# First version of a four-layer graph residual-norm kernel in raw Bass: panel sweeps over the adjacency, layer norms between them, and a rank-decayed final product

A Trainium2 kernel in raw Bass, reviewed for correctness before it was run.

## The reference

~~~python
import numpy as np
import jax
import jax.numpy as jnp
def _softmax(x, axis=-1):
    return jax.nn.softmax(x, axis=axis)
def _gelu(x):
    return jax.nn.gelu(x, approximate=True)
def _silu(x):
    return jax.nn.silu(x)
def _sigmoid(x):
    return jax.nn.sigmoid(x)
def _layernorm(x, axis=-1, eps=1e-05):
    m = jnp.mean(x, axis=axis, keepdims=True)
    v = jnp.var(x, axis=axis, keepdims=True)
    return (x - m) / jnp.sqrt(v + eps)
def _scatter_add(tgt, idx, src, axis=0):
    return tgt.at[idx].add(src)
def _segment_sum(src, seg, n):
    return jax.ops.segment_sum(src, seg, n)
kernel_name = 'mk_adj_resnorm_d4_adj_r2_9ef2d0'
def setup_inputs(seed: int=0):
    np.random.seed(seed)
    _w = jnp.asarray
    def _rec_inputs():
        import jax
        import jax.numpy as jnp
        _gk = jax.random.key(seed)
        x = 0.0001732 + 1 * jax.random.normal(jax.random.fold_in(_gk, 1), (5120, 64), jnp.float32)
        _a = jax.random.bernoulli(jax.random.fold_in(_gk, 2), 0.003125, (5120, 5120))
        _af = _a.astype(jnp.float32)
        _af = _af * jax.random.uniform(jax.random.fold_in(_gk, 3), (5120, 5120), jnp.float32, 0.05, 0.02)
        adj = _af
        return (x, adj)
    x, adj = _rec_inputs()
    def _L0_gnn_setup():
        import jax, jax.numpy as jnp
        import numpy as np
        N_USERS = 2048
        N_ITEMS = 3072
        EMB = 64
        LN_EPS = 1e-05
        key = jax.random.key(seed)
        ks = jax.random.split(key, 10)
        N = N_USERS + N_ITEMS
        ego = jax.random.normal(ks[0], (N, EMB), jnp.float32)
        adj = (jax.random.uniform(ks[1], (N, N), jnp.float32) < 0.01).astype(jnp.float32) * 0.02
        xav = float(np.sqrt(6.0 / (EMB + EMB)))
        W_u = jax.random.uniform(ks[2], (EMB, EMB), jnp.float32, -xav, xav)
        W_i = jax.random.uniform(ks[3], (EMB, EMB), jnp.float32, -xav, xav)
        diag_u = jax.random.uniform(ks[4], (N_USERS,), jnp.float32, 0.99, 1.01)
        diag_i = jax.random.uniform(ks[5], (N_ITEMS,), jnp.float32, 0.99, 1.01)
        par_u = jax.random.uniform(ks[6], (2,), jnp.float32, 0.0, 0.99)
        par_i = jax.random.uniform(ks[7], (2,), jnp.float32, 0.0, 0.99)
        ln_gamma = jnp.ones((EMB,), jnp.float32)
        ln_beta = jnp.zeros((EMB,), jnp.float32)
        return {'ego_embeddings': ego, 'adj': adj, 'W_u': W_u, 'diag_u': diag_u, 'par_u': par_u, 'W_i': W_i, 'diag_i': diag_i, 'par_i': par_i, 'ln_gamma': ln_gamma, 'ln_beta': ln_beta}
    _L0_gnn_all = _L0_gnn_setup()
    _L0_gnn_in = {k: v for k, v in _L0_gnn_all.items() if k in ('W_u', 'diag_u', 'par_u', 'W_i', 'diag_i', 'par_i', 'ln_gamma', 'ln_beta')}
    del _L0_gnn_all
    def _L1_gnn_setup():
        import jax, jax.numpy as jnp
        import numpy as np
        N = 8192
        F_IN = 64
        F_OUT = 64
        key = jax.random.key(seed)
        k1, k2, k3 = jax.random.split(key, 3)
        x = jax.random.normal(k1, (N, F_IN), dtype=jnp.float32)
        adj = jax.random.randint(k2, (N, N), 0, 2).astype(jnp.float32)
        W = jax.random.normal(k3, (F_IN, F_OUT), dtype=jnp.float32) * (1.0 / np.sqrt(F_IN))
        b = jnp.zeros((F_OUT,), dtype=jnp.float32)
        return {'x': x, 'adj': adj, 'W': W, 'b': b}
    _L1_gnn_all = _L1_gnn_setup()
    _L1_gnn_in = {k: v for k, v in _L1_gnn_all.items() if k in ('W', 'b')}
    del _L1_gnn_all
    def _L2_gnn_setup():
        import jax, jax.numpy as jnp
        import numpy as np
        N = 5000
        DIM = 64
        F_CONST = 1.0
        B_CONST = 0.1
        R_CONST = 0.01
        key = jax.random.key(seed)
        k1, k2 = jax.random.split(key)
        t = jnp.zeros((1,), dtype=jnp.float32)
        x = jax.random.uniform(k1, (N, DIM), dtype=jnp.float32)
        A = jax.random.uniform(k2, (N, N), dtype=jnp.float32)
        return {'t': t, 'x': x, 'A': A}
    _L2_gnn_all = _L2_gnn_setup()
    _L2_gnn_in = {k: v for k, v in _L2_gnn_all.items() if k in ('t',)}
    del _L2_gnn_all
    def _L3_gnn_setup():
        import jax, jax.numpy as jnp
        import numpy as np
        N, D_IN, D_OUT = (4096, 64, 64)
        MAX_NEIGH = 100
        DECAY = 0.5
        key = jax.random.key(seed)
        k1, k2, k3, k4 = jax.random.split(key, 4)
        stdv = 1.0 / np.sqrt(D_OUT)
        inputs = {'input': jax.random.normal(k1, (N, D_IN), dtype=jnp.float32), 'adj': jax.random.randint(k2, (N, N), 0, 2).astype(jnp.float32), 'weight': jax.random.uniform(k3, (D_IN, D_OUT), minval=-stdv, maxval=stdv, dtype=jnp.float32), 'bias': jax.random.uniform(k4, (D_OUT,), minval=-stdv, maxval=stdv, dtype=jnp.float32)}
        return inputs
    _L3_gnn_all = _L3_gnn_setup()
    _L3_gnn_in = {k: v for k, v in _L3_gnn_all.items() if k in ('weight', 'bias')}
    del _L3_gnn_all
    return {'x': x, 'adj': adj, 'L0_gnn_W_u': _L0_gnn_in['W_u'], 'L0_gnn_diag_u': _L0_gnn_in['diag_u'], 'L0_gnn_par_u': _L0_gnn_in['par_u'], 'L0_gnn_W_i': _L0_gnn_in['W_i'], 'L0_gnn_diag_i': _L0_gnn_in['diag_i'], 'L0_gnn_par_i': _L0_gnn_in['par_i'], 'L0_gnn_ln_gamma': _L0_gnn_in['ln_gamma'], 'L0_gnn_ln_beta': _L0_gnn_in['ln_beta'], 'L1_gnn_W': _L1_gnn_in['W'], 'L1_gnn_b': _L1_gnn_in['b'], 'L2_gnn_t': _L2_gnn_in['t'], 'L3_gnn_weight': _L3_gnn_in['weight'], 'L3_gnn_bias': _L3_gnn_in['bias']}
def reference(x, adj, L0_gnn_W_u, L0_gnn_diag_u, L0_gnn_par_u, L0_gnn_W_i, L0_gnn_diag_i, L0_gnn_par_i, L0_gnn_ln_gamma, L0_gnn_ln_beta, L1_gnn_W, L1_gnn_b, L2_gnn_t, L3_gnn_weight, L3_gnn_bias):
    import jax
    import jax.numpy as jnp
    def _L0_gnn_ref(ego_embeddings, adj, W_u, diag_u, par_u, W_i, diag_i, par_i, ln_gamma, ln_beta):
        import jax, jax.numpy as jnp
        import numpy as np
        N_USERS = 2048
        N_ITEMS = 3072
        EMB = 64
        LN_EPS = 1e-05
        nu = diag_u.shape[0]
        res = ego_embeddings
        ego_u = ego_embeddings[:nu]
        ego_i = ego_embeddings[nu:]
        u = par_u[0] * par_u[1] * (diag_u[:, None] * ego_u @ W_u) + ego_u
        i = par_i[0] * par_i[1] * (diag_i[:, None] * ego_i @ W_i) + ego_i
        e = jnp.concatenate([u, i], axis=0)
        h = adj @ (adj.T @ e)
        mu = jnp.mean(h, axis=-1, keepdims=True)
        var = jnp.var(h, axis=-1, keepdims=True)
        out = (h - mu) * jax.lax.rsqrt(var + LN_EPS) * ln_gamma + ln_beta + res
        return out
    def _L1_gnn_ref(x, adj, W, b):
        import jax, jax.numpy as jnp
        import numpy as np
        N = 8192
        F_IN = 64
        F_OUT = 64
        deg = adj.sum(axis=0) + 1.0
        dinv = jnp.where(deg > 0, jax.lax.rsqrt(deg), 0.0)
        xw = x @ W
        z = dinv[:, None] * xw
        out = dinv[:, None] * (adj.T @ z + z) + b
        return jax.nn.relu(out)
    def _L2_gnn_ref(t, x, A):
        import jax, jax.numpy as jnp
        import numpy as np
        N = 5000
        DIM = 64
        F_CONST = 1.0
        B_CONST = 0.1
        R_CONST = 0.01
        Ax = A @ x
        outer = R_CONST * jnp.sum(x * Ax, axis=1, keepdims=True)
        return F_CONST - B_CONST * x - outer
    def _L3_gnn_ref(input, adj, weight, bias):
        import jax, jax.numpy as jnp
        import numpy as np
        N, D_IN, D_OUT = (4096, 64, 64)
        MAX_NEIGH = 100
        DECAY = 0.5
        support = input @ weight
        mask = (adj != 0).astype(support.dtype)
        rank = jnp.cumsum(mask, axis=1)
        deg = rank[:, -1:]
        k = jnp.minimum(deg, float(MAX_NEIGH))
        pos = rank - (deg - k)
        w = mask * jnp.where(pos > 0, DECAY ** (k - pos), 0.0)
        out = w @ support + bias
        return out
    x = _layernorm(x + _L0_gnn_ref(x, adj, L0_gnn_W_u, L0_gnn_diag_u, L0_gnn_par_u, L0_gnn_W_i, L0_gnn_diag_i, L0_gnn_par_i, L0_gnn_ln_gamma, L0_gnn_ln_beta), axis=-1)
    x = _layernorm(x + _L1_gnn_ref(x, adj, L1_gnn_W, L1_gnn_b), axis=-1)
    x = _layernorm(x + _L2_gnn_ref(L2_gnn_t, x, adj), axis=-1)
    x = _layernorm(x + _L3_gnn_ref(x, adj, L3_gnn_weight, L3_gnn_bias), axis=-1)
    return x
_drawn_inputs = setup_inputs
def setup_inputs(seed=0):
    import zlib
    import numpy as np
    out = dict(_drawn_inputs(seed))
    spreads = {'L0_gnn_ln_gamma': (1.0, 0.2), 'L0_gnn_ln_beta': (0.0, 0.1), 'L1_gnn_b': (0.0, 0.1)}
    factors = {'L0_gnn_diag_u': 8.0, 'L0_gnn_W_i': 5.56, 'L0_gnn_diag_i': 8.0}
    for name, (base, spread) in spreads.items():
        noise = np.random.default_rng([zlib.crc32(name.encode()), seed]).standard_normal(out[name].shape)
        drawn = base * np.exp(spread * noise) if base else spread * noise
        out[name] = jnp.asarray(drawn.astype(out[name].dtype))
    for name, factor in factors.items():
        out[name] = (out[name] * factor).astype(out[name].dtype)
    return out
~~~

## The kernel

A first version; none has passed the check yet.

The kernel runs all four graph layers on one core. It streams the 5120 × 5120 adjacency in 256-column panels. Sweep 0 computes `adj @ (adj.T @ e)` and also produces the degrees and an fp8 mask saved to DRAM. Sweep 1 feeds layer 1's output panel by panel into layer 2's product.
The last layer builds the weights `0.5 ** (deg - rank)` directly as bf16 exponent bits. It gets them from triangular matmuls over the mask and multiplies them with a support split into three bf16 parts. Five engine programs are hand-synchronised with counting semaphores, and the work between sweeps is pipelined in groups of eight row blocks.

~~~python
from contextlib import ExitStack
import concourse.bass as bass
from concourse import mybir
P = 128
F32 = mybir.dt.float32
BF16 = mybir.dt.bfloat16
I16 = mybir.dt.int16
FP8 = mybir.dt.float8e4
ALU = mybir.AluOpType
ACT = mybir.ActivationFunctionType
AX_X = mybir.AxisListType.X
BANK = 512
LN_EPS = 1e-5
F_CONST, B_CONST, R_CONST = 1.0, 0.1, 0.01
MAX_NEIGH = 100
STEP = 128.0
W_UNIT = 2.0 ** (127 - MAX_NEIGH)
def resnorm_kernel(nc, x, adj, W_u, diag_u, par_u, W_i, diag_i, par_i, gamma, beta, W1, b1, W3, b3, out):
    N, F = x.shape
    K = N // P
    JP = 2
    PW = JP * P
    NP = N // PW
    KU = diag_u.shape[0] // P
    GK = 4
    NG = K // GK
    NS = K // 2
    BACK = 4
    SQRT_SLOT = 8
    P2_SLOT = NS // 2
    NB = 5
    KB = K // NB
    RW = KB * P
    MS = RW // PW
    assert N == NB * 2 * BANK and NS - P2_SLOT == NB * JP and NP % 2 == 0 and NP >= 4 and 2 * F == P
    x_d = x.rearrange("(k p) f -> p k f", p=P)
    out_d = out.rearrange("(k p) f -> p k f", p=P)
    adj_d = adj.rearrange("(k p) c -> p k c", p=P)
    mask_d = nc.dram_tensor("mask_t", [NP, NB, P, JP * RW], FP8, kind="Internal").ap()
    ctx = ExitStack()
    with ctx:
        def sb(name, shape, dt=F32):
            return ctx.enter_context(nc.sbuf_tensor(name, shape, dt))
        def sem(name):
            return ctx.enter_context(nc.semaphore(name))
        xa = sb("xa", [P, K, F])
        xb = sb("xb", [P, K, F])
        ez = sb("ez", [P, K, F])
        at = [sb(f"at{i}", [P, JP, N]) for i in range(2)]
        nat = sb("nat", [P, K, PW])
        mask = nat[:, :, :].rearrange("p k c -> p (k c)").bitcast(FP8).rearrange("p (j r) -> p j r", j=K)
        hT = sb("hT", [P, NB * BANK])
        xT = sb("xT", [P, K // 2, P])
        hg = sb("hg", [P, KB, F])
        hs = sb("hs", [P, KB, F])
        tT = sb("tT", [P, PW])
        tv = [sb(f"tv{i}", [P, JP, F]) for i in range(2)]
        cy = sb("cy", [P, JP, F])
        cc = sb("cc", [P, JP, F])
        s_region = sb("s_region", [P, K * 3 * F], BF16)
        s12 = s_region[:, 0:K * 2 * F].rearrange("p (k c) -> p k c", k=K)
        s3 = s_region[:, K * 2 * F:K * 3 * F].rearrange("p (k c) -> p k c", k=K)
        mstage = [s_region[:, m * JP * RW // 2:(m + 1) * JP * RW // 2].bitcast(FP8) for m in range(NB)]
        wbits = [[sb(f"wbits{c}{i}", [P, BANK], I16) for i in range(2)] for c in range(2)]
        W2 = sb("W2", [P, 4, P])
        ident = sb("ident", [P, P])
        upto = sb("upto", [P, P], BF16)
        rest = sb("rest", [P, P], BF16)
        rows = sb("rows", [P, 4, F])
        par = sb("par", [P, 4])
        dg = sb("dg", [K, P])
        g = sb("g", [P, K])
        degp = sb("degp", [P, K, NB])
        dinv = sb("dinv", [P, K])
        sm = sb("sm", [P, 8, K])
        hacc = ctx.enter_context(nc.psum_tensor("hacc", [P, NB * BANK], F32))
        tacc = ctx.enter_context(nc.psum_tensor("tacc", [P, BANK], F32))
        turn = [ctx.enter_context(nc.psum_tensor(f"turn{i}", [P, BANK], F32)) for i in range(2)]
        in_small = sem("in_small")
        made_zero = sem("made_zero")
        consts = sem("consts")
        nat_in = [sem(f"nat_in{i}") for i in range(NG)]
        mask_in = [sem(f"mask_in{i}") for i in range(NB)]
        mask_out = [sem(f"mask_out{i}") for i in range(NB)]
        out_done = sem("out_done")
        nat_used = [sem(f"nat_used{s}") for s in range(2)]
        tr_done = [sem(f"tr_done{s}") for s in range(2)]
        at_ready = [sem(f"at_ready{s}") for s in range(2)]
        tT_ready = [sem(f"tT_ready{s}") for s in range(2)]
        back_done = [sem(f"back_done{s}") for s in range(2)]
        tv_ready = [sem(f"tv_ready{s}") for s in range(2)]
        p2_done = [sem(f"p2_done{s}") for s in range(2)]
        mask_made = sem("mask_made")
        var_ready = sem("var_ready")
        sd_ready = sem("sd_ready")
        chain = sem("chain")
        hT_ready = [sem(f"hT_ready{s}") for s in range(2)]
        h_back = [sem(f"h_back{s}") for s in range(2)]
        h_read = [sem(f"h_read{s}") for s in range(2)]
        x_ready = [sem(f"x_ready{s}") for s in range(3)]
        xt_done = [sem(f"xt_done{s}") for s in range(3)]
        xT_ready = [sem(f"xT_ready{s}") for s in range(3)]
        xw_done = [sem(f"xw_done{s}") for s in range(3)]
        v_ready = [sem(f"v_ready{s}") for s in range(3)]
        dg_done = sem("dg_done")
        cnt_done = sem("cnt_done")
        w_ready = sem("w_ready")
        w_used = sem("w_used")
        o_done = sem("o_done")
        oT_ready = sem("oT_ready")
        o_back = sem("o_back")
        o_read = sem("o_read")
        y_ready = sem("y_ready")
        NVARS0, NVARS1 = 1 + 2 * NB, NP + NB
        block = ctx.enter_context(nc.Block())
        @block.sync
        def _(sp):
            sp.dma_start(xa[:, :, :], x_d).then_inc(in_small, 16)
            sp.dma_start(dg[0:KU, :], diag_u.rearrange("(k p) -> k p", p=P)).then_inc(in_small, 16)
            sp.dma_start(dg[KU:K, :], diag_i.rearrange("(k p) -> k p", p=P)).then_inc(in_small, 16)
            for i, v in enumerate((par_u, par_i)):
                sp.dma_start(par[:, 2 * i:2 * i + 2], v.rearrange("(a n) -> a n", a=1).broadcast_to([P, 2])).then_inc(in_small, 16)
            for i, v in enumerate((gamma, beta, b1, b3)):
                sp.dma_start(rows[:, i, :], v.rearrange("(a n) -> a n", a=1).broadcast_to([P, F])).then_inc(in_small, 16)
            sp.wait_ge(made_zero, 1)
            for i, w in enumerate((W_u, W_i, W1, W3)):
                for h in range(2):
                    sp.dma_start(W2[h * F:(h + 1) * F, i, h * F:(h + 1) * F], w).then_inc(in_small, 16)
            def load(s, p, grp):
                sp.dma_start(nat[:, GK * grp:GK * (grp + 1), :],
                             adj_d[:, GK * grp:GK * (grp + 1), bass.ds(p * PW, PW)]).then_inc(nat_in[grp], 16)
            def panel_io(s, p, last):
                for m in range(NB):
                    if s == 0:
                        sp.wait_ge(mask_made, p * NB + m + 1)
                        sp.dma_start(mask_d[bass.ds(p, 1), m, :, :].rearrange("a p c -> p (a c)"), mstage[m]).then_inc(mask_out[m], 16)
                    if not last:
                        for grp in (2 * m, 2 * m + 1):
                            sp.wait_ge(nat_used[s], p * NG + grp + 1)
                            load(s, p + 1, grp)
            for s in range(2):
                for grp in range(NG):
                    if s == 1:
                        sp.wait_ge(nat_used[0], (NP - 1) * NG + grp + 1)
                    load(s, 0, grp)
                with sp.Fori(0, NP - 1) as p:
                    panel_io(s, p, False)
                panel_io(s, NP - 1, True)
            def load_mask(r, q):
                lo = NP - 4 * (q + 1)
                sp.dma_start(mask[:, 2 * lo:2 * lo + 8, :].rearrange("p (n j) r -> p n (j r)", j=JP),
                             mask_d[lo:lo + 4, bass.ds(r, 1), :, :].rearrange("n a p c -> p (n a) c")).then_inc(mask_in[q], 16)
            sp.wait_ge(nat_used[1], NP * NG)
            for m in range(NB):
                sp.wait_ge(mask_out[m], 16 * NP)
            for q in range(NB):
                load_mask(0, q)
            with sp.Fori(1, NB) as r:
                for q in range(NB):
                    sp.wait_ge(w_used, (r - 1) * K + 8 * (q + 1))
                    load_mask(r, q)
            with sp.Fori(0, NB) as r:
                sp.wait_ge(y_ready, 2 * r + 2)
                sp.dma_start(out_d[:, bass.ds(r * KB, KB), :], xa[:, bass.ds(r * KB, KB), :]).then_inc(out_done, 16)
            sp.wait_ge(out_done, 16 * NB)
        @block.gpsimd
        def _(pool):
            pool.memset(W2[:, :, :], 0.0).then_inc(made_zero, 1)
            pool.memset(ident[:, :], 0.0).then_inc(consts, 1)
            pool.memset(upto[:, :], -STEP).then_inc(consts, 1)
            pool.memset(rest[:, :], -STEP).then_inc(consts, 1)
            pool.wait_ge(consts, 3)
            pool.affine_select(out=ident[:, :], in_=ident[:, :], compare_op=ALU.not_equal, fill=1.0,
                               base=0, pattern=[[-1, P]], channel_multiplier=1).then_inc(consts, 1)
            pool.affine_select(out=upto[:, :], in_=upto[:, :], compare_op=ALU.is_ge, fill=0.0,
                               base=0, pattern=[[-1, P]], channel_multiplier=1).then_inc(consts, 1)
            pool.affine_select(out=rest[:, :], in_=rest[:, :], compare_op=ALU.is_ge, fill=0.0,
                               base=0, pattern=[[1, P]], channel_multiplier=-1).then_inc(consts, 1)
            pool.wait_ge(consts, 6)
            pool.affine_select(out=upto[:, :], in_=upto[:, :], compare_op=ALU.not_equal, fill=STEP * MAX_NEIGH,
                               base=0, pattern=[[-1, P]], channel_multiplier=1).then_inc(consts, 1)
            pool.affine_select(out=rest[:, :], in_=rest[:, :], compare_op=ALU.not_equal,
                               fill=-STEP * (MAX_NEIGH + 1),
                               base=0, pattern=[[-1, P]], channel_multiplier=1).then_inc(consts, 1)
        @block.tensor
        def _(pe):
            mm = nc.tensor.matmul
            def turned(dst, src):
                return mm(dst, src, ident[0:src.shape[0], 0:src.shape[0]], start=True, stop=True, is_transpose=True)
            def project(n, src, weight_of):
                for b in range(NB):
                    pe.wait_ge(x_ready[n], b + 1)
                    for q in range(KB // 2):
                        k = b * KB + 2 * q
                        last = turned(tacc[:, q * P:(q + 1) * P],
                                      src[:, k:k + 2, :].rearrange("p k f -> p (k f)"))
                    last.then_inc(xt_done[n], 1)
                    pe.wait_ge(xT_ready[n], b + 1)
                    for q in range(KB // 2):
                        last = mm(hacc[:, b * BANK + q * P:b * BANK + (q + 1) * P], xT[:, b * KB // 2 + q, :],
                                  W2[:, weight_of(b * KB), :], start=True, stop=True)
                    last.then_inc(xw_done[n], 1)
            def first_product(s, p, k):
                h = k % 2
                return mm(tacc[h * F:(h + 1) * F, 0:PW], ez[:, k, :], nat[:, k, :],
                          start=(k < 2), stop=(k >= K - 2), skip_group_check=True)
            def second_product(s, p, n, first, last_panel=False):
                c, j = n // JP, n % JP
                for h in range(2):
                    last = mm(hacc[h * F:(h + 1) * F, c * BANK:(c + 1) * BANK], tv[p % 2][:, j, :],
                              at[p % 2][:, j, (2 * c + h) * BANK:(2 * c + h + 1) * BANK],
                              start=(first and j == 0), stop=(last_panel and j == JP - 1), skip_group_check=True)
                if n == NB * JP - 1:
                    last.then_inc(p2_done[s], 1)
            def back(s, p, par_):
                pe.wait_ge(tT_ready[s], p)
                for j in range(JP):
                    last = turned(turn[(par_ + BACK) % 2][:, j * P:(j + 1) * P], tT[:, j * P:(j + 1) * P])
                last.then_inc(back_done[s], 1)
            def panel(s, p, par_, first, second_first):
                for q in range(NS):
                    idx = q + (q >= BACK)
                    if q == BACK and not first:
                        pe.wait_ge(at_ready[s], p * NS + BACK - 2 + 1)
                        back(s, p, par_)
                    if idx == BACK + 2 and not first:
                        pe.wait_ge(tv_ready[s], p)
                    elif idx == BACK + 2:
                        pe.wait_ge(at_ready[s], BACK - 2 + 1)
                    elif not (first and q < 2):
                        prev = p * NS + (q - 2 if q < BACK or q > BACK + 1 else q - 1)
                        pe.wait_ge(at_ready[s], prev + 1)
                    if q % 2 == 0:
                        pe.wait_ge(nat_in[q // 2], 16 * (p + 1 + s * NP))
                    bank = turn[(par_ + idx) % 2]
                    for kk in range(2):
                        for j in range(JP):
                            last = turned(bank[:, j * PW + kk * P:j * PW + (kk + 1) * P],
                                          nat[:, 2 * q + kk, j * P:(j + 1) * P])
                    last.then_inc(tr_done[s], 1)
                    if q == 0 and not first:
                        pe.wait_ge(tT_ready[s], p)
                    for kk in range(2):
                        last = first_product(s, p, 2 * q + kk)
                    if q % 2 == 1:
                        last.then_inc(nat_used[s], 1)
                    if q >= P2_SLOT and not first:
                        second_product(s, (par_ + 1) % 2, q - P2_SLOT, second_first)
            def sweep(s):
                panel(s, 0, 0, True, False)
                panel(s, 1, 1, False, True)
                with pe.Fori(1, NP // 2) as h:
                    panel(s, 2 * h, 0, False, False)
                    panel(s, 2 * h + 1, 1, False, False)
                pe.wait_ge(at_ready[s], NP * NS)
                back(s, NP, 0)
                pe.wait_ge(tv_ready[s], NP)
                for n in range(NB * JP):
                    second_product(s, 1, n, False, True)
                for b in range(NB):
                    pe.wait_ge(hT_ready[s], b + 1)
                    if b >= 2:
                        pe.wait_ge(h_read[s], b - 1)
                    for q in range(4):
                        last = turned(turn[b % 2][:, q * P:(q + 1) * P], hT[:, b * BANK + q * P:b * BANK + (q + 1) * P])
                    last.then_inc(h_back[s], 1)
            pe.wait_ge(in_small, 16 * 17)
            pe.wait_ge(consts, 8)
            turned(tacc[:, 0:K], dg[:, :]).then_inc(dg_done, 1)
            project(0, xa, lambda k: 0 if k < KU else 1)
            pe.wait_ge(v_ready[0], NB)
            sweep(0)
            project(1, xb, lambda k: 2)
            pe.wait_ge(v_ready[1], NB)
            sweep(1)
            project(2, xb, lambda k: 3)
            pe.wait_ge(v_ready[2], NB)
            cnt = [hacc[:, c * BANK:(c + 1) * BANK] for c in range(2)]
            acc = [hacc[:, (2 + c) * BANK:(3 + c) * BANK] for c in range(2)]
            def weigh(r, n):
                j = K - 1 - n
                pe.wait_ge(w_ready, (r * K + n) * 2 + 2)
                for c in range(2):
                    mm(acc[c], s12[:, j, :], wbits[c][n % 2][:, :].bitcast(BF16), start=(n == 0), stop=False,
                       skip_group_check=True)
                for c in range(2):
                    last = mm(acc[c][c * F:(c + 1) * F, :], s3[:, j, :], wbits[c][n % 2][:, :].bitcast(BF16),
                              start=False, stop=(n == K - 1), skip_group_check=True)
                last.then_inc(w_used, 1)
            with pe.Fori(0, NB) as r:
                for n in range(K):
                    j = K - 1 - n
                    if n % 8 == 0:
                        pe.wait_ge(mask_in[n // 8], r * 16 + 16)
                    for c in range(2):
                        mm(cnt[c], upto[:, :], mask[:, j, c * BANK:(c + 1) * BANK], start=(n == 0),
                           stop=False, skip_group_check=True).then_inc(cnt_done, 1)
                    if n > 0:
                        weigh(r, n - 1)
                    if n < K - 1:
                        if n == 0:
                            pe.wait_ge(w_ready, r * K * 2 + 2)
                        for c in range(2):
                            if n > 0:
                                pe.wait_ge(w_ready, (r * K + n) * 2 + c + 1)
                            mm(cnt[c], rest[:, :], mask[:, j, c * BANK:(c + 1) * BANK], start=False,
                               stop=False, skip_group_check=True)
                weigh(r, K - 1)
                for c in range(2):
                    pe.wait_ge(oT_ready, r * 2 + c + 1)
                    for q in range(4):
                        last = turned(turn[c][:, q * P:(q + 1) * P], hT[:, c * BANK + q * P:c * BANK + (q + 1) * P])
                    last.then_inc(o_back, 1)
        @block.scalar
        def _(act):
            copy = ACT.Copy
            def root(i, n):
                act.wait_ge(var_ready, i + 1)
                nc.scalar.activation(sm[:, 3, 0:n], sm[:, 2, 0:n], ACT.Sqrt).then_inc(sd_ready, 1)
            def project(n, b):
                act.wait_ge(xt_done[n], b + 1)
                nc.scalar.activation(xT[:, b * KB // 2:(b + 1) * KB // 2, :].rearrange("p q i -> p (q i)"),
                                     tacc[:, :], copy).then_inc(xT_ready[n], 1)
            def panel(s, p, par_, first, reused):
                for q in range(NS):
                    idx = q + (q >= BACK)
                    if q == 0 and reused and s == 0:
                        act.wait_ge(mask_made, (p - 1) * NB)
                    act.wait_ge(tr_done[s], p * NS + q + 1)
                    nc.scalar.activation(at[par_][:, :, q * PW:(q + 1) * PW],
                                         turn[(par_ + idx) % 2][:, :].rearrange("p (j c) -> p j c", j=JP),
                                         copy).then_inc(at_ready[s], 1)
                    if q == SQRT_SLOT and s == 1 and not first:
                        root(NVARS0 + p - 1, JP)
            for b in range(NB):
                project(0, b)
            for s in range(2):
                if s == 1:
                    act.wait_ge(mask_made, NP * NB)
                panel(s, 0, 0, True, False)
                panel(s, 1, 1, False, False)
                with act.Fori(1, NP // 2) as h:
                    panel(s, 2 * h, 0, False, True)
                    panel(s, 2 * h + 1, 1, False, True)
                if s == 1:
                    root(NVARS0 + NP - 1, JP)
                act.wait_ge(p2_done[s], NP)
                for b in range(NB):
                    nc.scalar.activation(hT[:, b * BANK:(b + 1) * BANK], hacc[:, b * BANK:(b + 1) * BANK],
                                         copy).then_inc(hT_ready[s], 1)
                if s == 0:
                    root(0, K)
                for b in range(NB):
                    if s == 0:
                        root(1 + 2 * b, KB)
                        root(2 + 2 * b, KB)
                    else:
                        root(NVARS0 + NP + b, KB)
                    project(s + 1, b)
            with act.Fori(0, NB) as r:
                for n in range(K):
                    for c in range(2):
                        act.wait_ge(cnt_done, (r * K + n) * 2 + c + 1)
                        if n >= 2:
                            act.wait_ge(w_used, r * K + n - 1)
                        nc.scalar.activation(wbits[c][n % 2][:, :], hacc[:, c * BANK:(c + 1) * BANK], ACT.Relu).then_inc(w_ready, 1)
                for c in range(2):
                    root(NVARS0 + NVARS1 + 2 * r + c, 4)
        @block.vector
        def _(dve):
            V = nc.vector
            done = [0]
            def link(ins):
                done[0] = done[0] + 1
                ins.then_inc(chain, 1)
                dve.wait_ge(chain, done[0])
            def over_f(col, n):
                return col.rearrange("p (n a) -> p n a", a=1).broadcast_to([P, n, F])
            def over_n(row, n):
                return row.rearrange("p (a f) -> p a f", a=1).broadcast_to([P, n, F])
            def inverse_root(i, n):
                v, sd, r0, u = (sm[:, c, 0:n] for c in (2, 3, 4, 5))
                dve.wait_ge(sd_ready, i + 1)
                link(V.reciprocal(r0, sd))
                link(V.tensor_tensor(u, r0, r0, ALU.mult))
                link(V.tensor_tensor(u, u, v, ALU.mult))
                link(V.tensor_scalar(u, u, -0.5, 1.5, ALU.mult, ALU.add))
                link(V.tensor_tensor(u, u, r0, ALU.mult))
                return u
            def layer_norm(dst, src, tmp, i, n):
                mean, ss, var = sm[:, 0, 0:n], sm[:, 1, 0:n], sm[:, 2, 0:n]
                link(V.tensor_reduce(mean, src, AX_X, ALU.add))
                link(V.tensor_scalar(mean, mean, 1.0 / F, None, ALU.mult))
                link(V.tensor_tensor(src, src, over_f(mean, n), ALU.subtract))
                link(V.tensor_tensor(tmp, src, src, ALU.mult))
                link(V.tensor_reduce(ss, tmp, AX_X, ALU.add))
                V.tensor_scalar(var, ss, 1.0 / F, LN_EPS, ALU.mult, ALU.add).then_inc(var_ready, 1)
                r = inverse_root(i, n)
                return V.tensor_tensor(dst, src, over_f(r, n), ALU.mult)
            dve.wait_ge(in_small, 16 * 17)
            link(V.tensor_tensor(sm[:, 6, 0:1], par[:, 0:1], par[:, 1:2], ALU.mult))
            link(V.tensor_tensor(sm[:, 6, 1:2], par[:, 2:3], par[:, 3:4], ALU.mult))
            dve.wait_ge(dg_done, 1)
            link(V.tensor_scalar(g[:, 0:KU], tacc[:, 0:KU], sm[:, 6, 0:1], None, ALU.mult))
            V.tensor_scalar(g[:, KU:K], tacc[:, KU:K], sm[:, 6, 1:2], None, ALU.mult).then_inc(x_ready[0], NB)
            dve.wait_ge(x_ready[0], NB)
            def group(t, b):
                return t[:, b * KB:(b + 1) * KB, :]
            def bank(b):
                return hacc[:, b * BANK:(b + 1) * BANK].rearrange("p (n f) -> p n f", n=KB)
            for b in range(NB):
                dve.wait_ge(xw_done[0], b + 1)
                link(V.tensor_tensor(hg[:, :, :], bank(b), over_f(g[:, b * KB:(b + 1) * KB], KB), ALU.mult))
                V.tensor_tensor(group(ez, b), hg[:, :, :], group(xa, b), ALU.add).then_inc(v_ready[0], 1)
            def take(s, p):
                dve.wait_ge(nat_used[s], (p + 1) * NG)
                return V.tensor_copy(tT[:, :], tacc[:, 0:PW]).then_inc(tT_ready[s], 1)
            def halves(par_):
                return turn[(par_ + BACK) % 2][:, 0:PW].rearrange("p (j h f) -> p j f h", j=JP, h=2)
            def masks(p, par_, m, first):
                rows_ = slice(m * RW, (m + 1) * RW)
                dve.wait_ge(at_ready[0], p * NS + MS * (m + 1))
                if not first:
                    dve.wait_ge(mask_out[m], p * 16)
                V.tensor_reduce(degp[:, bass.ds(p * JP, JP), m], at[par_][:, :, rows_], AX_X, ALU.add)
                V.tensor_scalar(mstage[m].rearrange("p (j r) -> p j r", j=JP), at[par_][:, :, rows_], 0.0, None,
                                ALU.not_equal, saturate=False).then_inc(mask_made, 1)
            def panel0(p, par_, first):
                if not first:
                    dve.wait_ge(back_done[0], p)
                    V.tensor_reduce(tv[1 - par_][:, :, :], halves(par_), AX_X, ALU.add).then_inc(tv_ready[0], 1)
                for m in range(NB - 1):
                    masks(p, par_, m, first)
                take(0, p)
                masks(p, par_, NB - 1, first)
            panel0(0, 0, True)
            panel0(1, 1, False)
            with dve.Fori(1, NP // 2) as h:
                panel0(2 * h, 0, False)
                panel0(2 * h + 1, 1, False)
            dve.wait_ge(back_done[0], NP)
            V.tensor_reduce(tv[1][:, :, :], halves(0), AX_X, ALU.add).then_inc(tv_ready[0], 1)
            dve.wait_ge(mask_made, NP * NB)
            link(V.tensor_reduce(sm[:, 0, :], degp[:, :, :], AX_X, ALU.add))
            link(V.tensor_scalar(sm[:, 0, :], sm[:, 0, :], 1.0, None, ALU.add))
            link(V.tensor_scalar(sm[:, 1, :], sm[:, 0, :], 0.0, None, ALU.is_gt))
            V.tensor_scalar(sm[:, 2, :], sm[:, 0, :], 2.0 ** -100, None, ALU.max).then_inc(var_ready, 1)
            r = inverse_root(0, K)
            link(V.tensor_tensor(dinv[:, :], r, sm[:, 1, :], ALU.mult))
            def turned_group(s, b):
                dve.wait_ge(h_back[s], b + 1)
                return turn[b % 2][:, :].rearrange("p (q h f) -> p h q f", q=4, h=2)
            def by_half(t):
                return t.rearrange("p (h q) f -> p h q f", h=2)
            def finish_z(b):
                dve.wait_ge(xw_done[1], b + 1)
                V.tensor_tensor(group(ez, b), bank(b), over_f(dinv[:, b * KB:(b + 1) * KB], KB),
                                ALU.mult).then_inc(v_ready[1], 1)
            for b in range(NB):
                src = turned_group(0, b)
                ins = V.tensor_copy(by_half(hg[:, :, :]), src)
                ins.then_inc(h_read[0], 1)
                dve.wait_ge(h_read[0], b + 1)
                link(layer_norm(hg[:, :, :], hg[:, :, :], hs[:, :, :], 1 + 2 * b, KB))
                link(V.tensor_tensor(hg[:, :, :], hg[:, :, :], over_n(rows[:, 0, :], KB), ALU.mult))
                link(V.tensor_tensor(hg[:, :, :], hg[:, :, :], over_n(rows[:, 1, :], KB), ALU.add))
                link(V.scalar_tensor_tensor(hg[:, :, :], group(xa, b), 2.0, hg[:, :, :], ALU.mult, ALU.add))
                layer_norm(group(xb, b), hg[:, :, :], hs[:, :, :], 2 + 2 * b, KB).then_inc(x_ready[1], 1)
                if b:
                    finish_z(b - 1)
            finish_z(NB - 1)
            def x2_of(p, par_):
                dve.wait_ge(back_done[1], p)
                blk = bass.ds((p - 1) * JP, JP)
                link(V.tensor_reduce(cy[:, :, :], halves(par_), AX_X, ALU.add))
                link(V.tensor_tensor(cy[:, :, :], cy[:, :, :], ez[:, blk, :], ALU.add))
                link(V.tensor_tensor(cy[:, :, :], cy[:, :, :], over_f(dinv[:, blk], JP), ALU.mult))
                link(V.tensor_tensor(cy[:, :, :], cy[:, :, :], over_n(rows[:, 2, :], JP), ALU.add))
                link(V.scalar_tensor_tensor(cy[:, :, :], cy[:, :, :], 0.0, xb[:, blk, :], ALU.max, ALU.add))
                dst = tv[1 - par_][:, :, :]
                layer_norm(dst, cy[:, :, :], cc[:, :, :], NVARS0 + p - 1, JP).then_inc(tv_ready[1], 1)
                dve.wait_ge(tv_ready[1], p)
                link(V.tensor_copy(xa[:, blk, :], dst))
            X2_LINKS = 5 + 5 + 5 + 1
            def panel1(p, par_, first):
                if not first:
                    x2_of(p, par_)
                take(1, p)
            panel1(0, 0, True)
            panel1(1, 1, False)
            before = done[0]
            with dve.Fori(1, NP // 2) as h:
                done[0] = before + (2 * h - 2) * X2_LINKS
                panel1(2 * h, 0, False)
                panel1(2 * h + 1, 1, False)
            done[0] = before + (NP - 2) * X2_LINKS
            x2_of(NP, 0)
            def finish_s(b):
                dve.wait_ge(xw_done[2], b + 1)
                link(V.tensor_scalar(hs[:, :, :], bank(b), W_UNIT, None, ALU.mult))
                s1, s2 = group(s12, b)[:, :, 0:F], group(s12, b)[:, :, F:2 * F]
                link(V.tensor_copy(s1, hs[:, :, :]))
                link(V.tensor_tensor(hs[:, :, :], hs[:, :, :], s1, ALU.subtract))
                link(V.tensor_copy(s2, hs[:, :, :]))
                V.tensor_tensor(group(s3, b), hs[:, :, :], s2, ALU.subtract).then_inc(v_ready[2], 1)
                dve.wait_ge(v_ready[2], b + 1)
            for m in range(NB):
                dve.wait_ge(mask_out[m], 16 * NP)
            for b in range(NB):
                src = turned_group(1, b)
                V.tensor_tensor(by_half(hg[:, :, :]), src, by_half(group(xa, b)), ALU.mult).then_inc(h_read[1], 1)
                dve.wait_ge(h_read[1], b + 1)
                link(V.tensor_reduce(sm[:, 6, 0:KB], hg[:, :, :], AX_X, ALU.add))
                link(V.tensor_scalar(sm[:, 6, 0:KB], sm[:, 6, 0:KB], R_CONST, None, ALU.mult))
                link(V.tensor_scalar(hg[:, :, :], group(xa, b), -B_CONST, F_CONST, ALU.mult, ALU.add))
                link(V.tensor_tensor(hg[:, :, :], hg[:, :, :], over_f(sm[:, 6, 0:KB], KB), ALU.subtract))
                link(V.tensor_tensor(hg[:, :, :], hg[:, :, :], group(xa, b), ALU.add))
                layer_norm(group(xb, b), hg[:, :, :], hs[:, :, :], NVARS0 + NP + b, KB).then_inc(x_ready[2], 1)
                dve.wait_ge(x_ready[2], b + 1)
                if b:
                    finish_s(b - 1)
            finish_s(NB - 1)
            O_LINKS = 3 + 5 + 5
            before = done[0]
            HK = KB // 2
            with dve.Fori(0, NB) as r:
                done[0] = before + r * (2 * O_LINKS)
                dve.wait_ge(w_used, r * K + K)
                for c in range(2):
                    V.tensor_copy(hT[:, c * BANK:(c + 1) * BANK], hacc[:, (2 + c) * BANK:(3 + c) * BANK]).then_inc(oT_ready, 1)
                for c in range(2):
                    blk = bass.ds(r * KB + c * HK, HK)
                    o = hg[:, c * HK:(c + 1) * HK, :]
                    dve.wait_ge(o_back, r * 2 + c + 1)
                    link(V.tensor_reduce(o, turn[c][:, :].rearrange("p (q h f) -> p q f h", q=4, h=2), AX_X, ALU.add))
                    link(V.tensor_tensor(o, o, over_n(rows[:, 3, :], HK), ALU.add))
                    link(V.tensor_tensor(o, o, xb[:, blk, :], ALU.add))
                    layer_norm(xa[:, blk, :], o, hs[:, 0:HK, :], NVARS0 + NVARS1 + r * 2 + c, HK).then_inc(y_ready, 1)
                    dve.wait_ge(y_ready, r * 2 + c + 1)
_INS = ['x', 'adj', 'L0_gnn_W_u', 'L0_gnn_diag_u', 'L0_gnn_par_u', 'L0_gnn_W_i', 'L0_gnn_diag_i', 'L0_gnn_par_i',
        'L0_gnn_ln_gamma', 'L0_gnn_ln_beta', 'L1_gnn_W', 'L1_gnn_b', 'L3_gnn_weight', 'L3_gnn_bias']
def kernel(**inputs):
    import numpy as _np
    import concourse.bacc as _bacc
    from concourse import mybir as _mybir
    from concourse.bass_utils import run_bass_kernel_spmd as _run
    nc = _bacc.Bacc("TRN2", target_bir_lowering=False, num_devices=1)
    arrays, args = {}, []
    for name in _INS:
        a = _np.ascontiguousarray(inputs[name])
        arrays[f"in_{name}"] = a
        args.append(nc.dram_tensor(f"in_{name}", a.shape, _mybir.dt.from_np(a.dtype), kind="ExternalInput").ap())
    shape = inputs['x'].shape
    args.append(nc.dram_tensor("out_x", shape, F32, kind="ExternalOutput").ap())
    resnorm_kernel(nc, *args)
    r = _run(nc, [arrays], core_ids=[0])
    return r.results[0]["out_x"]
~~~

## The check

The check is the build for the chip, then a run in the instruction-level simulator with its race detector on. The run must end, and the outputs must be finite and agree with the reference within bounds. The ways it can end:

A. it passes
B. a data race: two accesses to the same memory (SBUF, PSUM or DRAM) that nothing orders, a PSUM bank conflict among them
C. a semaphore race: a wait that different increments can meet, or an increment or clear that is not ordered with a wait and can change what the wait sees
D. deadlock or hang: instructions wait on each other for ever, whether the build finds the cycle, the simulator stops, or the run times out
E. NaN or inf turns up in an output or on the way
F. wrong values: finite, but they differ from the reference by more than the check allows
G. a read of memory that was never written or still holds another tile's data, or an access out of bounds
H. the build refuses the kernel: no space, an operand or instruction that the hardware rules do not allow, or a check of the builder such as low-precision accumulation
I. the chip stops the program with an error

## The review, before the run

With the given shapes K=40, NP=20, NS=20, NG=10, NB=5 and KB=8.

**Space.** The SBUF tensors sum to about 207,700 bytes per partition, under the roughly 208 KiB usable. PSUM is exactly eight banks: `hacc` 5, `tacc` 1, `turn` 2.

**Loads.** `in_small` gets 1+2+2+4+8 = 17 DMAs and every wait is for 16·17. Each `nat_in[grp]` has one DMA in flight, gated by `nat_used[s] >= p * NG + grp + 1`. Safe.

**`turn` in a panel.** There are 21 slots including the back transpose, so banks alternate across panels. q=0 waits for slot 18 of the previous panel, q=4 for q=3, and q=5 for `tv_ready`. In the first panel q=5 waits for `at_ready` 3. All match the last reader of the bank.

**`at`, `tv`, `tT`, `tacc`.** ACT overwrites `at[par_]` after `tr_done`, which follows the old second product in PE order, and after `mask_made >= (p - 1) * NB`. `tT_ready` guards the restart of `tacc`. `back_done`, `tv_ready` and `p2_done` each reach 20. Safe.

**`mstage`.** DVE waits `mask_out[m] >= p * 16` before rewriting. Safe.

**Accumulation flags.** The two 64-partition halves of `tacc` and `hacc` are separate quadrants, so their starts do not clear each other. The `acc` start covers both halves before the `s3` matmul.

**Mask arithmetic.** `upto` plus `rest` gives −128 everywhere. 12800 and 12928 are exact in bf16. Relu yields exponent field 100−cnt, and `W_UNIT` undoes the bias.

**Least trusted: the hand-over from sweep 0 to `project(1, ...)`.** Three in-order programs meet there.

- PE runs the tail of `sweep(0)` completely before `project(1, xb, ...)`. The tail has five turns over two banks, with `if b >= 2: pe.wait_ge(h_read[s], b - 1)`. The turn at b=4 therefore needs `h_read[0] >= 3`, meaning DVE has read group 2. That wait is needed, because b=4 reuses the bank of b=2.
- DVE handles one group fully before reading the next. Group 0 raises `h_read[0]` to 1 and finishes with roots 1 and 2. Group 1 raises it to 2, then calls `layer_norm(..., 1 + 2 * b, KB)` with i=3. Its `inverse_root` waits `sd_ready >= 4`.
- ACT runs `root(1 + 2 * b, KB)`, `root(2 + 2 * b, KB)`, `project(s + 1, b)` for each b. After roots 0, 1 and 2, `sd_ready` is 3. ACT then enters `project(1, 0)` and waits `xt_done[1] >= 1` before it can reach root 3.
- `xt_done[1]` is raised only inside PE's `project(1, ...)`, after the tail.

The cycle is: PE at b=4 needs `h_read` 3 (it holds 2). DVE needs `sd_ready` 4 (it holds 3). ACT needs `xt_done[1]` 1 (it holds 0). That last one needs PE past b=4. No other instruction raises any of the three.

A second cycle lies behind it. Even with the roots available, `if b: finish_z(b - 1)` at b=1 waits `xw_done[1] >= 1`, also produced after the tail, and `h_read` is still 2. The tail of sweep 1 has the same shape with `finish_s` and `project(2, ...)`. With at most four groups the two banks would suffice; NB is 5.

**What could come earlier.** DVE rewrites `hg` in the next group while the preceding unwaited op read it. This is a write-after-read on an in-order engine, and a strict detector could object. The bf16 × fp8 matmuls, `saturate=False` and the increment by 5 on `x_ready[0]` are small build risks. Numerics are fp32 with a Newton step after the square root and look sound.

Chances: A 3%, B 7%, C 2%, D 80%, E 1%, F 2%, G 1%, H 4%, I 0%.

Forecast: D

## The result

The version failed with a data race.

~~~text
RaceCondition: Single-core race (core 0)
WRITE(hg) without proper synchronization with prior op READ(hg) which is DVE instruction #6, but this WRITE is only synchronized with DVE instructions through #5.
Prior Instruction I-4205 : DVE TensorTensor wait:S[chain]>=4 out=[dt.float32@ez_set:[[2560, 128], [1, 512]]] in=[dt.float32@hg_set:[[512, 128], [1, 512]], dt.float32@xa_set:[[2560, 128], [1, 512]]] op=AluOpType.add  update:S[v_ready0]++1
Current Instruction I-4207 : DVE TensorTensor wait:S[xw_done0]>=2 out=[dt.float32@hg_set:[[512, 128], [1, 512]]] in=[dt.float32@hacc_set+512:[[2560, 128], [1, 512]], dt.float32@g_set+8:[[40, 128], [1, 8], [0, 64]]] op=AluOpType.mult  update:S[chain]++1
~~~

## The repair

A later version passed the same check. Against the failing version:

~~~diff
--- before.py
+++ after.py
@@ -6,6 +6,7 @@
 BF16 = mybir.dt.bfloat16
 I16 = mybir.dt.int16
 FP8 = mybir.dt.float8e4
+U8 = mybir.dt.uint8
 ALU = mybir.AluOpType
 ACT = mybir.ActivationFunctionType
 AX_X = mybir.AxisListType.X
@@ -36,7 +37,7 @@
     x_d = x.rearrange("(k p) f -> p k f", p=P)
     out_d = out.rearrange("(k p) f -> p k f", p=P)
     adj_d = adj.rearrange("(k p) c -> p k c", p=P)
-    mask_d = nc.dram_tensor("mask_t", [NP, NB, P, JP * RW], FP8, kind="Internal").ap()
+    mask_d = nc.dram_tensor("mask_t", [NP, NB, P, JP * RW], U8, kind="Internal").ap()
     ctx = ExitStack()
     with ctx:
         def sb(name, shape, dt=F32):
@@ -89,6 +90,7 @@
         tT_ready = [sem(f"tT_ready{s}") for s in range(2)]
         back_done = [sem(f"back_done{s}") for s in range(2)]
         tv_ready = [sem(f"tv_ready{s}") for s in range(2)]
+        back_read = [tv_ready[0], sem("back_read1")]
         p2_done = [sem(f"p2_done{s}") for s in range(2)]
         mask_made = sem("mask_made")
         var_ready = sem("var_ready")
@@ -111,8 +113,12 @@
         o_back = sem("o_back")
         o_read = sem("o_read")
         y_ready = sem("y_ready")
+        passed = {nc.sync: sem("passed_sp"), nc.tensor: sem("passed_pe")}
         NVARS0, NVARS1 = 1 + 2 * NB, NP + NB
         block = ctx.enter_context(nc.Block())
+        def wait_alone(eng, semaphore, value):
+            eng.wait_ge(semaphore, value)
+            eng.sem_inc(passed[eng], 1)
         @block.sync
         def _(sp):
             sp.dma_start(xa[:, :, :], x_d).then_inc(in_small, 16)
@@ -132,8 +138,8 @@
             def panel_io(s, p, last):
                 for m in range(NB):
                     if s == 0:
-                        sp.wait_ge(mask_made, p * NB + m + 1)
-                        sp.dma_start(mask_d[bass.ds(p, 1), m, :, :].rearrange("a p c -> p (a c)"), mstage[m]).then_inc(mask_out[m], 16)
+                        wait_alone(sp, mask_made, p * NB + m + 1)
+                        sp.dma_start(mask_d[bass.ds(p, 1), m, :, :].rearrange("a p c -> p (a c)"), mstage[m].bitcast(U8)).then_inc(mask_out[m], 16)
                     if not last:
                         for grp in (2 * m, 2 * m + 1):
                             sp.wait_ge(nat_used[s], p * NG + grp + 1)
@@ -148,7 +154,7 @@
                 panel_io(s, NP - 1, True)
             def load_mask(r, q):
                 lo = NP - 4 * (q + 1)
-                sp.dma_start(mask[:, 2 * lo:2 * lo + 8, :].rearrange("p (n j) r -> p n (j r)", j=JP),
+                sp.dma_start(mask.bitcast(U8)[:, 2 * lo:2 * lo + 8, :].rearrange("p (n j) r -> p n (j r)", j=JP),
                              mask_d[lo:lo + 4, bass.ds(r, 1), :, :].rearrange("n a p c -> p (n a) c")).then_inc(mask_in[q], 16)
             sp.wait_ge(nat_used[1], NP * NG)
             for m in range(NB):
@@ -157,10 +163,10 @@
                 load_mask(0, q)
             with sp.Fori(1, NB) as r:
                 for q in range(NB):
-                    sp.wait_ge(w_used, (r - 1) * K + 8 * (q + 1))
+                    wait_alone(sp, w_used, (r - 1) * K + 8 * (q + 1))
                     load_mask(r, q)
             with sp.Fori(0, NB) as r:
-                sp.wait_ge(y_ready, 2 * r + 2)
+                wait_alone(sp, y_ready, 2 * r + 2)
                 sp.dma_start(out_d[:, bass.ds(r * KB, KB), :], xa[:, bass.ds(r * KB, KB), :]).then_inc(out_done, 16)
             sp.wait_ge(out_done, 16 * NB)
         @block.gpsimd
@@ -187,8 +193,10 @@
             mm = nc.tensor.matmul
             def turned(dst, src):
                 return mm(dst, src, ident[0:src.shape[0], 0:src.shape[0]], start=True, stop=True, is_transpose=True)
-            def project(n, src, weight_of):
+            def project(n, src, weight_of, ahead=None):
                 for b in range(NB):
+                    if ahead and b + 2 < NB:
+                        ahead(b + 2)
                     pe.wait_ge(x_ready[n], b + 1)
                     for q in range(KB // 2):
                         k = b * KB + 2 * q
@@ -224,7 +232,7 @@
                         pe.wait_ge(at_ready[s], p * NS + BACK - 2 + 1)
                         back(s, p, par_)
                     if idx == BACK + 2 and not first:
-                        pe.wait_ge(tv_ready[s], p)
+                        pe.wait_ge(back_read[s], p)
                     elif idx == BACK + 2:
                         pe.wait_ge(at_ready[s], BACK - 2 + 1)
                     elif not (first and q < 2):
@@ -244,6 +252,8 @@
                         last = first_product(s, p, 2 * q + kk)
                     if q % 2 == 1:
                         last.then_inc(nat_used[s], 1)
+                    if q == P2_SLOT and not first:
+                        pe.wait_ge(tv_ready[s], p)
                     if q >= P2_SLOT and not first:
                         second_product(s, (par_ + 1) % 2, q - P2_SLOT, second_first)
             def sweep(s):
@@ -257,23 +267,24 @@
                 pe.wait_ge(tv_ready[s], NP)
                 for n in range(NB * JP):
                     second_product(s, 1, n, False, True)
-                for b in range(NB):
+                def turn_group(b):
                     pe.wait_ge(hT_ready[s], b + 1)
                     if b >= 2:
                         pe.wait_ge(h_read[s], b - 1)
                     for q in range(4):
                         last = turned(turn[b % 2][:, q * P:(q + 1) * P], hT[:, b * BANK + q * P:b * BANK + (q + 1) * P])
                     last.then_inc(h_back[s], 1)
+                turn_group(0)
+                turn_group(1)
+                project(s + 1, xb, lambda k: s + 2, turn_group)
             pe.wait_ge(in_small, 16 * 17)
             pe.wait_ge(consts, 8)
             turned(tacc[:, 0:K], dg[:, :]).then_inc(dg_done, 1)
             project(0, xa, lambda k: 0 if k < KU else 1)
             pe.wait_ge(v_ready[0], NB)
             sweep(0)
-            project(1, xb, lambda k: 2)
             pe.wait_ge(v_ready[1], NB)
             sweep(1)
-            project(2, xb, lambda k: 3)
             pe.wait_ge(v_ready[2], NB)
             cnt = [hacc[:, c * BANK:(c + 1) * BANK] for c in range(2)]
             acc = [hacc[:, (2 + c) * BANK:(3 + c) * BANK] for c in range(2)]
@@ -291,7 +302,7 @@
                 for n in range(K):
                     j = K - 1 - n
                     if n % 8 == 0:
-                        pe.wait_ge(mask_in[n // 8], r * 16 + 16)
+                        wait_alone(pe, mask_in[n // 8], r * 16 + 16)
                     for c in range(2):
                         mm(cnt[c], upto[:, :], mask[:, j, c * BANK:(c + 1) * BANK], start=(n == 0),
                            stop=False, skip_group_check=True).then_inc(cnt_done, 1)
@@ -299,10 +310,10 @@
                         weigh(r, n - 1)
                     if n < K - 1:
                         if n == 0:
-                            pe.wait_ge(w_ready, r * K * 2 + 2)
+                            wait_alone(pe, w_ready, r * K * 2 + 2)
                         for c in range(2):
                             if n > 0:
-                                pe.wait_ge(w_ready, (r * K + n) * 2 + c + 1)
+                                wait_alone(pe, w_ready, (r * K + n) * 2 + c + 1)
                             mm(cnt[c], rest[:, :], mask[:, j, c * BANK:(c + 1) * BANK], start=False,
                                stop=False, skip_group_check=True)
                 weigh(r, K - 1)
@@ -412,6 +423,7 @@
                 dve.wait_ge(xw_done[0], b + 1)
                 link(V.tensor_tensor(hg[:, :, :], bank(b), over_f(g[:, b * KB:(b + 1) * KB], KB), ALU.mult))
                 V.tensor_tensor(group(ez, b), hg[:, :, :], group(xa, b), ALU.add).then_inc(v_ready[0], 1)
+                dve.wait_ge(v_ready[0], b + 1)
             def take(s, p):
                 dve.wait_ge(nat_used[s], (p + 1) * NG)
                 return V.tensor_copy(tT[:, :], tacc[:, 0:PW]).then_inc(tT_ready[s], 1)
@@ -466,13 +478,15 @@
                 link(V.tensor_tensor(hg[:, :, :], hg[:, :, :], over_n(rows[:, 1, :], KB), ALU.add))
                 link(V.scalar_tensor_tensor(hg[:, :, :], group(xa, b), 2.0, hg[:, :, :], ALU.mult, ALU.add))
                 layer_norm(group(xb, b), hg[:, :, :], hs[:, :, :], 2 + 2 * b, KB).then_inc(x_ready[1], 1)
+                dve.wait_ge(x_ready[1], b + 1)
                 if b:
                     finish_z(b - 1)
             finish_z(NB - 1)
             def x2_of(p, par_):
                 dve.wait_ge(back_done[1], p)
                 blk = bass.ds((p - 1) * JP, JP)
-                link(V.tensor_reduce(cy[:, :, :], halves(par_), AX_X, ALU.add))
+                V.tensor_reduce(cy[:, :, :], halves(par_), AX_X, ALU.add).then_inc(back_read[1], 1)
+                dve.wait_ge(back_read[1], p)
                 link(V.tensor_tensor(cy[:, :, :], cy[:, :, :], ez[:, blk, :], ALU.add))
                 link(V.tensor_tensor(cy[:, :, :], cy[:, :, :], over_f(dinv[:, blk], JP), ALU.mult))
                 link(V.tensor_tensor(cy[:, :, :], cy[:, :, :], over_n(rows[:, 2, :], JP), ALU.add))
@@ -481,7 +495,7 @@
                 layer_norm(dst, cy[:, :, :], cc[:, :, :], NVARS0 + p - 1, JP).then_inc(tv_ready[1], 1)
                 dve.wait_ge(tv_ready[1], p)
                 link(V.tensor_copy(xa[:, blk, :], dst))
-            X2_LINKS = 5 + 5 + 5 + 1
+            X2_LINKS = 4 + 5 + 5 + 1
             def panel1(p, par_, first):
                 if not first:
                     x2_of(p, par_)
~~~

## Which parts matter

Each of these was run through the same check:

- only the part of the repair at lines 9 to 92 (from `ALU = mybir.AluOpType`) of the failing version: was refused by the build ("ValueError: only gpsimd can initiate dmas that cast (dtypes that differ, or float32r to float32r), but attempted to cast in_=AP(tensor=SBTensorHandle(name='s_region', shape=VecI64([128, 15360]), dtype=dt.float8e4, base_partition=0, manual_sbuf_range=None, manual_base_name=None, donated_from=None), offset=0, ap=[[15360, 128], [1, 2048]], const_val=None, runtime_checks=(), dep_tracking_offset=None) to out=AP(tensor=DRamTensorHandle(name='mask_t', shape=VecI64([20, 5, 128, 2048]), dtype=dt.uint8, base_partition=0, manual_sbuf_range=None, manual_base_name=No")
- the repair without its part at lines 247 to 267 (from `if q >= P2_SLOT and not first:`) of the failing version: deadlocked ("DeadlockException: Deadlock detected! / simulate(): machine quiescent with 37 timeline(s) still parked — deadlock: /   core 0 I-1312: parked on DeviceAcquire { device: Engine { engine: PE, component: WAIT_STAGE }, role: OTHER, parts: DeviceParts { mask: 65535, mode: 0 } }")
- the repair without its part at lines 273 to 305 (from `project(1, xb, lambda k: 2)`) of the failing version: failed with a data race ("PsumBankConflict: PSUM bank conflict (core 0): PE WRITE(hacc) and the earlier DVE READ(hacc) both use PSUM bank 3, partitions 0-31, and nothing orders them: the earlier instruction is DVE instruction #408 and engine PE is only synchronized with DVE instructions through #407. Two engines may not access one 2048-byte PSUM bank within the same 32-partition quadrant at the same time, reads included and whether or not their bytes overlap (here partitions 0-127 on DVE and 0-127 on PE): the bank is one single-ported RAM per partition and the hardware does not a")
- the repair without its part at lines 415 to 484 (from `def take(s, p):`) of the failing version: failed with a data race, as before

## Why

The fault is in DVE's first layer-0 loop, before any panel is swept:

`link(V.tensor_tensor(hg[:, :, :], bank(b), over_f(g[:, b * KB:(b + 1) * KB], KB), ALU.mult))`
`V.tensor_tensor(group(ez, b), hg[:, :, :], group(xa, b), ALU.add).then_inc(v_ready[0], 1)`

There is one `hg`, rewritten on each of the five trips. `link` makes DVE wait for the product before the sum reads it. Nothing makes DVE wait for the sum before the next trip's product overwrites `hg`.

The message can be counted out. The two `par` products are DVE instructions #1 and #2, and the two scalings into `g` are #3 and #4. Trip b=0 issues its product as #5 and its sum as #6.

The linked instructions so far are #1, #2, #3 and #5, so the sum carries `wait:S[chain]>=4`, as printed. Trip b=1 then waits only for `S[xw_done0]>=2` and writes `hg` from `hacc_set+512`, the second bank.

DVE has observed its own completions through #5, but #6 is the reader. The `xw_done` wait adds no order, because PE reaches that increment without waiting on `v_ready[0]`.

The repair adds `dve.wait_ge(v_ready[0], b + 1)` after the sum. Only these sums raise `v_ready[0]`, so b+1 means that trip b has finished reading. This is a real ordering and not a silencing of the check.

The repair without its part at lines 415 to 484 failed with a data race, as before. That part also holds `dve.wait_ge(x_ready[1], b + 1)` and the `back_read` lines in `x2_of`, so the `v_ready` line was not run alone. The printed message is what singles it out.

The `x_ready[1]` wait closes the same pattern later. The last op of a group's second layer norm reads `hg`, and the next group's `V.tensor_copy(by_half(hg[:, :, :]), src)` overwrites it. By the code that would be a further race of the same kind; not run.

Other parts of the repair remove hangs that lie behind the race. None was isolated by a run.

- **Tail of sweep 0.** In PE order, the turn at b=4 (waiting for `h_read[0]` 3) stands before `project(1, ...)`, which raises `xt_done[1]`. In ACT order, `project(s + 1, b)` of b=0 (waiting for `xt_done[1]`) stands before root 3. In DVE order, group 1's wait for root 3 stands before group 2's `h_read`. So PE waits for DVE, DVE for ACT, and ACT for PE. Interleaving `turn_group` with `project` breaks this cycle.
- **Sweep 1.** In PE order, the q=5 wait for `tv_ready[1]` stands before the transposes of q=6 to 8. In ACT order, the copies of q=6 to 8 stand before the root at `SQRT_SLOT` 8. In DVE order, the wait for that root stands before the last op of the layer norm, which raises `tv_ready[1]`. `back_read` and the later wait at `P2_SLOT` break it.

The run without lines 247 to 267 deadlocked. It had the old tail but also no `project(1, ...)` or `project(2, ...)` call at all, because their removal lies in another part. It therefore does not prove the first cycle by itself.

The run without lines 273 to 305 kept those calls beside the new ones in `sweep`. Its bank conflict is best read as a result of that doubled projection.

The `U8` change has nothing to do with the race. The part at lines 9 to 92 alone was refused, because it changes `mask_d` without the matching `bitcast`. Why `U8` and `wait_alone` were needed is not settled by the evidence.

## On a chip

Nothing shown settles whether this overwrite would do harm on a chip. The Trainium skill page "VectorE: DVE Perf Modes" says that the drain between Vector ops is not a data-visibility fence and measures stale same-engine reads after writes, but it gives no measurement for a write after a read. The two cycles listed above would each hang a chip as well, by the code's order of waits; not run.

## The review in hindsight

The review named the pattern, without placing it in the first loop, but chose another letter. It wrote: "DVE rewrites `hg` in the next group while the preceding unwaited op read it. This is a write-after-read on an in-order engine, and a strict detector could object." Then it gave B 7% and D 80%.

The step that went wrong was to let "in-order engine" stand for ordering. The kernel's own style says otherwise: `link` waits after many DVE ops, and later code follows such a last read with `dve.wait_ge(v_ready[2], b + 1)` or `dve.wait_ge(x_ready[2], b + 1)`. The first loop lacks such a wait.

The order in time was not the slip, since the review put this under "What could come earlier". The racing loop runs before `sweep(0)`, and the predicted cycle sits in that sweep's tail, so once the rewrite counts as a race the simulator meets it first.

The cycle itself is traced correctly, and the repair restructures exactly that place. The review passed over another cycle, in the panels of sweep 1. It said of the `turn` waits, "All match the last reader of the bank", without asking when `tv_ready[1]` is raised. That increment is on the last op of a layer norm whose root ACT issues only at `SQRT_SLOT` 8, while PE is already waiting at q=5.

## What to carry to other kernels

When a compute engine rewrites a scratch buffer on each trip of a loop, look at the last reader of the trip as well as the first: the next write needs a wait or an explicit drain that covers that reader's completion, directly or through another engine, even when both run on one engine. An increment given to another engine orders nothing on the issuing engine until that engine waits on it too, or on something raised after a wait on it. When several faults are found, place them in execution order before naming the first failure, because here the simulator stopped at a race in an early loop before it could come to a deadlock further on.
